# A change to a kernel

A Trainium2 kernel in raw Bass. Each change is traced through the code before it is run; then its result is given, and at the end why.

## The inputs

From the reference program:

~~~python
kernel_name = 'mk_macaron_d1_jaxref_r8_10a83b'
~~~

The reference program's inputs, by name, type and shape:

~~~text
L0_attn_x: float32 [16, 512, 128]
L0_attn_Wq: float32 [128, 128]
L0_attn_bq: float32 [128]
L0_attn_Wk: float32 [128, 128]
L0_attn_bk: float32 [128]
L0_attn_Wv: float32 [128, 128]
L0_attn_bv: float32 [128]
L0_attn_Wo: float32 [128, 128]
L0_attn_bo: float32 [128]
L0_attn_rel_emb: float32 [511, 8]
L0_ffn_ln_gamma: float32 [128]
L0_ffn_ln_beta: float32 [128]
L0_ffn_router_w: float32 [8, 128]
L0_ffn_gate_up_w: float32 [8, 768, 128]
L0_ffn_down_w: float32 [8, 128, 384]
L0_ffn_shared_gate_up_w: float32 [256, 128]
L0_ffn_shared_down_w: float32 [128, 128]
~~~

## The kernel

This version passes the check below. Parts that the changes do not touch are left out, as marked.

~~~python
from contextlib import ExitStack
import numpy as np
import concourse.bass as bass
from concourse import mybir
F32 = mybir.dt.float32
F32R = mybir.dt.float32r
BF16 = mybir.dt.bfloat16
I32 = mybir.dt.int32
U32 = mybir.dt.uint32
ALU = mybir.AluOpType
ACT = mybir.ActivationFunctionType
AX = mybir.AxisListType.X
P = 128
D = 128
B, L = 16, 512
TOK = B * L
NT = TOK // P
JT = L // P
NB = NT // JT
E, FF, SFF = 8, 384, 128
TOPK = 2
FC = FF // P
TR = 2 * P
REG = TOK + TR
ET = (TOPK * TOK) // TR + E
DX = D + 1
NPAD = (TR // P) * E
SPARE = NPAD + (TR // P) * (ET - (TOPK * TOK) // TR)
JP = 2 * JT
H, HD = 16, 8
MAXLEN = 256
LN_EPS = 1e-5
A8 = 8
NQ = L // A8
GT = 16
NG = NQ // GT
RELW = L + NQ - 1
KEYS32 = L // 32
REC = 3 * L
RING = 3
NPAIR = 3
BANKS = 2 * NPAIR
NS = 8
AHEAD = 2
VAT = (5, 13)
XT = 14
class Sems:
    def __init__(self, nc, ctx, prefix):
        self.nc, self.ctx, self.prefix, self.made = nc, ctx, prefix, {}
    def __call__(self, name):
        if name not in self.made:
            self.made[name] = self.ctx.enter_context(self.nc.semaphore(f"{self.prefix}_{name}"))
        return self.made[name]
def wait(eng, *pairs):
    pairs = [(s, v) for s, v in pairs if not (isinstance(v, int) and v <= 0)]
    for _, v in pairs:
        if not isinstance(v, int):
            eng.compute_val(v)
    for s, v in pairs:
        eng.wait_ge(s, v)
class Step:
    def __init__(self, lap, r):
        self.i, self.r = lap, r
    def n(self, off=0):
        return self.i * 4 + (self.r + off)
    def slot(self, off=0, ring=4):
        return (self.r + off) % ring
    def lap(self, off=0):
        return self.i + (self.r + off) // 4
    def pairs(self, off):
        return self.i * 2 + ((self.r + off) // 2 + 1)
    def pair(self, off):
        return (self.r + off) // 2 % 2
    def on(self, off, count):
        return not isinstance(self.i, int) or 0 <= self.n(off) < count
def run_steps(eng, first, last, loop_from, loop_to, emit):
    for s in range(first, loop_from):
        emit(Step(s // 4, s % 4))
    with eng.Fori(loop_from // 4, loop_to // 4) as i:
        for r in range(4):
            emit(Step(i, r))
    for s in range(loop_to, last):
        emit(Step(s // 4, s % 4))
class Chain:
    def __init__(self, eng, sem, base):
        self.eng, self.sem, self.base, self.k = eng, sem, base, 0
    def __call__(self, ins, hold=True):
        ins.then_inc(self.sem, 1)
        self.k += 1
        if hold:
            wait(self.eng, (self.sem, self.base + self.k))
def flat(ap):
    return ap.rearrange("p a b -> p (a b)")
def build(nc, T):
    with ExitStack() as top:
        def sb(ctx, name, shape, dt=F32):
            return ctx.enter_context(nc.sbuf_tensor(name, shape, dt))
        def ps(ctx, name, shape):
            return ctx.enter_context(nc.psum_tensor(name, shape, F32))
        def dram(name, shape):
            return nc.dram_tensor(name, shape, F32).ap()
        XR = sb(top, "residual", [P, NT, D])
# ... lines 103 to 113 left out
        K = dict(nc=nc, T=T, sb=sb, ps=ps, XR=XR, ident=ident, mhalf=mhalf, eps=eps, k1e=k1e, ke2=ke2, gam=gam, bet=bet, xd=xd, yd=yd,
                 rec=rec, otd=otd)
        with nc.semaphore("load_in") as s_in, nc.semaphore("load_c") as s_c, nc.Block() as block:
            @block.sync
            def _(sp):
                xv = T["x"].rearrange("(n p) d -> p n d", p=P)
                for q in range(4):
                    sp.dma_start(XR[:, 16 * q:16 * q + 16, :], xv[:, 16 * q:16 * q + 16, :]).then_inc(s_in, 16)
                sp.wait_ge(s_in, 64)
            @block.scalar
            def _(act):
                act.dma_start(ident[:], T["ident"]).then_inc(s_c, 16)
                act.dma_start(gam[:], T["gamma"]).then_inc(s_c, 16)
                act.dma_start(bet[:], T["beta"]).then_inc(s_c, 16)
                act.wait_ge(s_c, 48)
            @block.vector
            def _(dve):
                for dst, value in ((mhalf, -0.5), (eps, LN_EPS), (k1e, 1.0 + LN_EPS), (ke2, LN_EPS * LN_EPS)):
                    nc.vector.memset(dst[:], value)
        ffn(K, "f1", False)
        attention(K)
        ffn(K, "f2", True)
def ffn(K, tag, last):
    nc, sb = K["nc"], K["sb"]
    with ExitStack() as c:
        R = dict(
            DD=sb(c, tag + "_pdiff", [P, NT]),
# ... lines 141 to 152 left out
def dispatch(K, tag, R, add_attention):
    nc, T, sb, ps, XR, ident, gam, bet, mhalf, k1e, ke2, xd = (
        K[k] for k in ("nc", "T", "sb", "ps", "XR", "ident", "gam", "bet", "mhalf", "k1e", "ke2", "xd"))
    DD, run, Wh, Wl, Wd = (R[k] for k in ("DD", "run", "Wh", "Wl", "Wd"))
    tag = tag + "d"
    WCH = E * 2 * FF // NB
    with ExitStack() as c:
# ... lines 160 to 177 left out
        M = [sb(c, f"{tag}_M{q}", [P, JP, E], BF16) for q in range(2)]
# ... lines 179 to 186 left out
        psR = ps(c, tag + "_psR", [P, L])
# ... lines 188 to 195 left out
        S = Sems(nc, c, tag)
# ... lines 197 to 204 left out
        KA, KC, KD, KE = 8, JT, 18, 8
        NW = 10 + 2 * add_attention
        block = c.enter_context(nc.Block())
        @block.sync
        def _(sp):
            for dst, src in ((rT, "routerT"), (w8, "w8"), (erow, "erow"), (tri, "tri"), (ones, "ones"),
                             (sgT, "shG"), (suT, "shU"), (sdT, "shD")):
                sp.dma_start(dst[:], T[src]).then_inc(s_w, 16)
            sp.dma_start(run[:], T["erow"]).then_inc(s_w, 16)
            sp.dma_start(tid[:], T["tid"]).then_inc(s_w, 16)
            if add_attention:
                sp.dma_start(wo[:], T["WoT"]).then_inc(s_w, 16)
                sp.dma_start(bo[:], T["bo"]).then_inc(s_w, 16)
            sp.dma_start(Wf[:], T["WguT"]).then_inc(s_wf, 16)
            sp.dma_start(Wd[:], T["WdT"]).then_inc(s_wf, 16)
            if add_attention:
                def emit(st_):
                    if st_.on(0, NB):
                        wait(sp, (s_o, st_.n(-3)))
                        sp.dma_start(Os[st_.slot()][:], K["otd"][bass.ds(st_.n(), 1), :, :].rearrange(
                            "a p n -> (a p) n")).then_inc(s_os[st_.slot()], 16)
                run_steps(sp, 0, NB, 4, NB, emit)
            sp.wait_ge(s_wf, 32)
        @block.gpsimd
        def _(pool):
            tt = nc.gpsimd.tensor_tensor
            pool.wait_ge(s_w, 16 * NW)
            def emit(s):
                if s.on(0, NB):
                    wait(pool, (s_A, KA * s.n(1)))
                    tt(ve[:], mv[s.slot()][:, :, 1], k1e[:], ALU.mult).then_inc(s_rs, 1)
                    wait(pool, (s_rs, 3 * s.n() + 1))
                    tt(vf[:], ve[:], ke2[:], ALU.add).then_inc(s_rs, 1)
                    wait(pool, (s_rs, 3 * s.n() + 2), (s_C, KC * s.n(-3)))
                    tt(rs[s.slot()][:], vf[:], mhalf[:], ALU.pow).then_inc(s_rs, 1)
                if s.on(-3, NB):
                    wait(pool, (s_nb, s.n(-2)), (s_id, TOPK * s.n(-2)), (s_E, KE * s.pairs(-3)))
                if s.on(-2, NB):
                    wait(pool, (s_C, KC * s.n(-1)))
                    for k in range(TOPK):
                        nc.gpsimd.tensor_copy(n0[k][s.slot(-2)][:, :, D].bitcast(U32),
                                              tid[:, k, bass.ds(JT * s.n(-2), JT)]).then_inc(s_id, 1)
                if s.on(-3, NB):
                    q = s.slot(-3)
                    for j in range(JT):
                        for k in range(TOPK):
                            at = s.slot(-3, 2) * JT + j
                            pool.indirect_dma_start(
                                xd, bass.IndirectOffsetOnAxis(idx[s.pair(-3)][:, k, at:at + 1], 0),
                                n0[k][q][:, j, :], None).then_inc(s_sc[q], 16)
            run_steps(pool, 0, NB + 3, 4, NB, emit)
            for q in range(4):
                pool.wait_ge(s_sc[q], 16 * TOPK * JT * (NB // 4))
        @block.vector
        def _(dve):
# ... lines 260 to 263 left out
            def bc(col):
                return col.unsqueeze(2).broadcast_to([P, JP, E])
            w8b = w8[:].unsqueeze(1).broadcast_to([P, JP, E])
            def emit(s):
                route = s.r % 2 == 1 and s.on(-3, NB)
                if add_attention and s.on(0, NB):
                    x = XR[:, bass.ds(JT * s.n(), JT), :]
                    wait(dve, (s_o, s.n(1)))
                    tt(x, x, psE[:], ALU.add).then_inc(s_oa, 1)
                    wait(dve, (s_oa, s.n(1)))
# ... lines 274 to 302 left out
                if s.on(-2, NB):
                    wait(dve, (s_sg, s.n(-1)), (s_dn, s.n(-3)))
                    tt(h[s.slot(-2, 2)][:], psU[:], sg[s.slot(-2, 2)][:], ALU.mult).then_inc(s_h, 1)
                if route:
                    m1 = v[:, 3, :]
# ... lines 308 to 311 left out
                    def pick(m, out):
                        ch(nc.vector.reduce_max(m, pr[:], AX))
                        ch(tt(eq[:], pr[:], bc(m), ALU.is_equal))
                        ch(tt(eq[:], eq[:], w8b, ALU.mult))
                        ch(nc.vector.reduce_max(v[:, 5, :], eq[:], AX))
                        ch(tt(out, eq[:], bc(v[:, 5, :]), ALU.is_equal))
# ... lines 318 to 324 left out
                if s.on(-3, NB):
                    x = XR[:, bass.ds(JT * s.n(-3), JT), :]
                    wait(dve, (s_dn, s.n(-2)))
                    nc.vector.scalar_tensor_tensor(out=x, in0=psY[:], scalar=0.5, in1=x,
                                                   op0=ALU.mult, op1=ALU.add).then_inc(s_add, 1)
                if route:
                    ce = Chain(dve, s_E, KE * (s.pairs(-3) - 1))
# ... lines 332 to 342 left out
        def _(act):
            act.wait_ge(s_wf, 32)
            def emit(s):
                if s.r % 2 == 1 and s.on(-3, NB):
                    wait(act, (s_D, KD * (s.pairs(-3) - 1) + 2))
                    nc.scalar.activation(ez[:], z[:], ACT.Exp).then_inc(s_ex, 1)
                if s.on(-1, NB):
                    q = s.slot(-1, 2)
                    wait(act, (s_tp, s.n()), (s_gu, s.n(-2)))
                    nc.scalar.activation(nT[q][:], psT[:], ACT.Identity, bias=bet[:], scale=gam[:]).then_inc(s_nT, 1)
                    q4 = s.slot(-1)
                    wait(act, (s_C, KC * s.n()))
                    nc.scalar.activation(n0[1][q4][:, :, 0:D], n0[0][q4][:, :, 0:D], ACT.Copy).then_inc(s_nb, 1)
                if s.on(-1, NB):
                    wait(act, (s_gu, s.n()), (s_h, s.n(-2)))
                    nc.scalar.activation(sg[q][:], psG[:], ACT.Silu).then_inc(s_sg, 1)
                if s.on(0, NB):
                    w = bass.ds(WCH * s.n(), WCH)
                    nc.scalar.activation(Wh[:, w], Wf[:, w], ACT.Copy).then_inc(s_hi, 1)
            run_steps(act, 0, NB + 2, 4, NB, emit)
        @block.tensor
        def _(pe):
            pe.wait_ge(s_w, 16 * NW)
            pe.wait_ge(s_bf, 2)
            def emit(s):
                if s.on(-1, NB):
                    q4, q = s.slot(-1), s.slot(-1, 2)
                    wait(pe, (s_C, KC * s.n()), (s_nT, s.n(-1)))
                    for j in range(JT):
                        t = nc.tensor.transpose(psT[:, j * P:(j + 1) * P], n0[0][q4][:, j, 0:D], ident[:])
                    t.then_inc(s_tp, 1)
                    wait(pe, (s_nT, s.n()), (s_D, KD * (s.pairs(-1) - 2)))
                    for j in range(JT):
                        at = (q * JT + j) * E
                        t = nc.tensor.matmul(psL[s.pair(-1)][:, at:at + E], nT[q][:, j * P:(j + 1) * P], rT[:],
                                             start=True, stop=True)
                    t.then_inc(s_lg, 1)
                    wait(pe, (s_sg, s.n(-1)), (s_h, s.n(-1)))
                    nc.tensor.matmul(psG[:], sgT[:], nT[q][:], start=True, stop=True)
                    nc.tensor.matmul(psU[:], suT[:], nT[q][:], start=True, stop=True).then_inc(s_gu, 1)
                if s.on(-2, NB):
                    q = s.slot(-2, 2)
                    wait(pe, (s_h, s.n(-1)), (s_add, s.n(-2)))
                    for j in range(JT):
                        t = nc.tensor.matmul(psY[:, j, :], h[q][:, j * P:(j + 1) * P], sdT[:], start=True, stop=True)
                    t.then_inc(s_dn, 1)
                if s.r % 2 == 1 and s.on(-3, NB):
                    m = M[s.pair(-3)]
                    wait(pe, (s_D, KD * s.pairs(-3)), (s_E, KE * (s.pairs(-3) - 1)))
                    nc.tensor.matmul(psR[:, 0:JP * E], trib[:], flat(m[:]), start=True, stop=False,
                                     skip_group_check=True)
                    for j in range(JP):
                        r = nc.tensor.matmul(psR[:, (j + 1) * E:(JP + 1) * E], onesb[:],
                                             m[:, j:j + 1, :].broadcast_to([P, JP - j, E]), start=False,
                                             stop=j == JP - 1, skip_group_check=True)
                    r.then_inc(s_rk, 1)
                if add_attention and s.on(1, NB):
                    oproj(s, 1)
            def oproj(s, off):
                q = s.slot(off)
                wait(pe, (s_os[q], 16 * (s.lap(off) + 1)), (s_oa, s.n(off)))
                nc.tensor.matmul(psE[:], ones[0:1, :], bo[:].unsqueeze(1).broadcast_to([1, JT, D]), start=True,
                                 stop=False, skip_group_check=True)
                for j in range(JT):
                    t = nc.tensor.matmul(psE[:, j, :], Os[q][:, j * P:(j + 1) * P], wo[:], start=False,
                                         stop=j == JT - 1, skip_group_check=True)
                t.then_inc(s_o, 1)
            if add_attention:
                oproj(Step(0, 0), 0)
            run_steps(pe, 0, NB + 2, 8, NB - 4 * add_attention, emit)
def tile_map(K, tag, R):
    nc, T, sb, xd = (K[k] for k in ("nc", "T", "sb", "xd"))
    DD, G1, G2, run, tab = (R[k] for k in ("DD", "G1", "G2", "run", "tab"))
    tag = tag + "m"
    with ExitStack() as c:
        erow = sb(c, tag + "_erow", [P, E])
        part = sb(c, tag + "_part", [P, 1])
# ... lines 420 to 431 left out
        S = Sems(nc, c, tag)
# ... lines 433 to 435 left out
        def _(sp):
            for dst, src in ((erow, "erow"), (part, "part"), (lower, "lower"), (tau, "tau"), (sto, "spareto")):
                sp.dma_start(dst[:], T[src]).then_inc(s_w, 16)
            sp.wait_ge(s_sp, 2)
            sp.dma_start(xd[E * REG:, :].rearrange("(c p) d -> p c d", p=P), spare[:, NPAD:, :]).then_inc(s_x, 16)
            sp.wait_ge(s_x, 16)
        @block.scalar
        def _(act):
            nc.scalar.activation(e2[:], DD[:], ACT.Exp).then_inc(s_a, 1)
        @block.gpsimd
        def _(pool):
            nc.gpsimd.memset(spare[:], 0.0).then_inc(s_sp, 1)
            pool.wait_ge(s_sp, 2)
            pool.wait_ge(s_v, 2 * (TR // P))
            for g in range(TR // P):
                for e in range(E):
                    pool.indirect_dma_start(xd, bass.IndirectOffsetOnAxis(pad[:, g, e:e + 1], 0), spare[:, g * E + e, :],
                                            None                                            ).then_inc(s_p, 16)
            pool.wait_ge(s_p, 16 * E * (TR // P))
        @block.vector
        def _(dve):
            ch = Chain(dve, s_v, 0)
            tt, ts = nc.vector.tensor_tensor, nc.vector.tensor_scalar
            cnt, tf, incl = (a[:, k, :] for k in range(3))
            dve.wait_ge(s_w, 80)
            dve.wait_ge(s_sp, 1)
            nc.vector.tensor_copy(spare[:, :, D].bitcast(U32), sto[:]).then_inc(s_sp, 1)
            for g in range(TR // P):
                ch(ts(a[:, 5, :], run[:], part[:], float(g * P), ALU.add, ALU.add))
                ch(nc.vector.tensor_copy(pad[:, g, :], a[:, 5, :]))
            ch(tt(cnt, run[:], erow[:], ALU.subtract))
            ch(ts(ti[:, 0, :], cnt, float(TR - 1), None, ALU.add))
            ch(ts(ti[:, 1, :], ti[:, 0, :], TR.bit_length() - 1, None, ALU.logical_shift_right))
            ch(nc.vector.tensor_copy(tf, ti[:, 1, :]))
            ch(tt(m[:], lower[:], tf.unsqueeze(1).broadcast_to([P, E, E]), ALU.mult))
            ch(nc.vector.reduce_sum(incl, m[:], AX))
            dve.wait_ge(s_a, 1)
            ch(ts(sh[:], e2[:], 1.0, None, ALU.add))
            ch(nc.vector.reciprocal(G2[:], sh[:]))
            ch(ts(G1[:], G2[:], 0.5, None, ALU.mult))
            ch(tt(G2[:], G1[:], e2[:], ALU.mult))
            ex, nb, ok, t0, t1, t2 = (tv[:, k, :] for k in range(6))
            ch(tt(cm[:], tau[:].unsqueeze(2).broadcast_to([1, ET, E]),
                  incl[0:1, :].unsqueeze(1).broadcast_to([1, ET, E]), ALU.is_ge))
            ch(nc.vector.reduce_sum(ex, cm[:], AX))
            ch(tt(cm[:], cm[:], tf[0:1, :].unsqueeze(1).broadcast_to([1, ET, E]), ALU.mult))
            ch(nc.vector.reduce_sum(nb, cm[:], AX))
            ch(ts(ok, ex, float(E), None, ALU.is_lt))
            ch(tt(t0, ex, ok, ALU.mult))
            ch(nc.vector.tensor_copy(tab[:, 0, :], t0))
            ch(ts(t1, ex, float(REG // TR), None, ALU.mult))
            ch(tt(t2, tau[:], nb, ALU.subtract))
            ch(tt(t1, t1, t2, ALU.add))
            ch(ts(t0, tau[:], float(E * REG // TR - (TOPK * TOK) // TR), None, ALU.add))
            ch(tt(t1, t1, t0, ALU.subtract))
            ch(tt(t1, t1, ok, ALU.mult))
            ch(tt(t2, t1, t0, ALU.add))
            ch(nc.vector.tensor_copy(tab[:, 1, :], t2))
def experts(K, tag, R):
    nc, sb, ps, ident, gam, bet, xd, yd = (K[k] for k in ("nc", "sb", "ps", "ident", "gam", "bet", "xd", "yd"))
    tab, Wh, Wl, Wd = (R[k] for k in ("tab", "Wh", "Wl", "Wd"))
    tag = tag + "x"
    NS = TR // P
    with ExitStack() as c:
# ... lines 500 to 514 left out
        S = Sems(nc, c, tag)
# ... lines 516 to 520 left out
        LOOP = (4, ET - 4)
        def expert(eng, s, off):
            return eng.value_load(tab[0:1, 0, bass.ds(s.n(off), 1)], min_val=0, max_val=E - 1)
        @block.sync
        def _(sp):
            def load(s, off):
                q = s.slot(off)
                row = sp.value_load(tab[0:1, 1, bass.ds(s.n(off), 1)], min_val=0, max_val=(E * REG + (SPARE - NPAD) * P) // TR - 1)
                wait(sp, (s_tx, s.n(off - 3)), (s_to, s.n(off - 3)))
                sp.dma_start(Xs[q][:], xd[bass.ds(row * TR, TR), :].rearrange("(g p) d -> p g d", p=P)
                             ).then_inc(s_ld[q], 16)
            for k in range(2):
                load(Step(0, k), 0)
            def emit(s):
                if s.on(2, ET):
                    load(s, 2)
            run_steps(sp, 0, ET, *LOOP, emit)
        @block.gpsimd
        def _(pool):
            nc.gpsimd.memset(none[:], 0).then_inc(s_no, 1)
            pool.wait_ge(s_no, 1)
            def emit(s):
                if s.on(-2, ET):
                    wait(pool, (s_to, s.n(-1)), (s_y, s.n(-1)))
                if s.on(0, ET):
                    q = s.slot()
                    wait(pool, (s_ld[q], 16 * (s.lap() + 1)), (s_st[q], 16 * NS * s.lap()))
                    col = Xs[q][:, :, D].bitcast(U32)
                    nc.gpsimd.tensor_tensor(to[q][:], col, none[:], ALU.add).then_inc(s_to, 1)
                if s.on(-2, ET):
                    q = s.slot(-2)
                    for g in range(NS):
                        pool.indirect_dma_start(yd, bass.IndirectOffsetOnAxis(to[q][:, g:g + 1], 0), Ys[q][:, g, :],
                                                None).then_inc(s_st[q], 16)
            run_steps(pool, 0, ET + 2, 4, ET, emit)
            for q in range(4):
                pool.wait_ge(s_st[q], 16 * NS * (ET // 4))
        @block.tensor
        def _(pe):
            def tx(s, off):
                q = s.slot(off)
                wait(pe, (s_ld[q], 16 * (s.lap(off) + 1)), (s_xf, s.n(off)))
                for g in range(NS):
                    m = nc.tensor.transpose(psX[:, g, :], Xs[q][:, g, 0:D], ident[:])
                m.then_inc(s_tx, 1)
            tx(Step(0, 0), 0)
            def emit(s):
                if s.on(1, ET):
                    tx(s, 1)
                if s.on(0, ET):
                    q = s.slot(0, 2)
                    wait(pe, (s_hl, 3 * s.n(1)))
                    for k in range(FC):
                        for at, (bank, half) in ((k * P, gate_at[k]), (FF + k * P, up_at[k])):
                            dst = psGU[q][bank][:, half, :]
                            wh, wl = (w[:, at:at + P] for w in (Th[q], Tl[q]))
                            nc.tensor.matmul(dst, wh, Xh[q][:], start=True, stop=False)
                            nc.tensor.matmul(dst, wh, Xl[q][:], start=False, stop=False)
                            m = nc.tensor.matmul(dst, wl, Xh[q][:], start=False, stop=True)
                    m.then_inc(s_gu, 1)
                if s.on(-1, ET):
                    q = s.slot(-1, 2)
                    e = expert(pe, s, -1)
                    wait(pe, (s_h, 2 * s.n()), (s_y, s.n(-1)))
                    for k in range(FC):
                        w = Wd[:, bass.ds(e * FC + k, 1), :].rearrange("p o n -> p (o n)")
                        for g in range(NS):
                            m = nc.tensor.matmul(psY[:, g, :], h[q][:, k, g * P:(g + 1) * P], w,
                                                 start=k == 0 and g == 0, stop=k == FC - 1 and g == NS - 1,
                                                 skip_group_check=True)
                    m.then_inc(s_dn, 1)
            run_steps(pe, 0, ET + 1, *LOOP, emit)
        @block.scalar
        def _(act):
            def xf(s, off):
                wait(act, (s_tx, s.n(off + 1)), (s_hl, 3 * s.n(off - 1)))
                nc.scalar.activation(Xf[s.slot(off, 2)][:], flat(psX[:]), ACT.Identity, bias=bet[:], scale=gam[:]
                                     ).then_inc(s_xf, 1)
            def weights(s, off):
                e = expert(act, s, off)
                nc.scalar.activation(Tl[s.slot(off, 2)][:], Wl[:, bass.ds(e * (2 * FF), 2 * FF)].bitcast(F32),
                                     ACT.Copy).then_inc(s_wl, 1)
            for k in range(2):
                weights(Step(0, k), 0)
            xf(Step(0, 0), 0)
            def emit(s):
                if s.on(1, ET):
                    xf(s, 1)
                if s.on(0, ET):
                    q = s.slot(0, 2)
                    wait(act, (s_gu, s.n(1)), (s_h, 2 * s.n(-1)))
                    nc.scalar.activation(sg[q][:, 0:2, :], psGU[q][0][:], ACT.Silu).then_inc(s_sg, 1)
                    nc.scalar.activation(sg[q][:, 2, :], psGU[q][1][:, 0, :], ACT.Silu).then_inc(s_sg, 1)
                if s.on(2, ET):
                    weights(s, 2)
            run_steps(act, 0, ET, *LOOP, emit)
        @block.vector
        def _(dve):
            def hilo(s, off):
                q = s.slot(off, 2)
                e = expert(dve, s, off)
                wait(dve, (s_xf, s.n(off + 1)), (s_gu, s.n(off - 1)))
                nc.vector.tensor_copy(Xh[q][:], Xf[q][:]).then_inc(s_hl, 1)
                nc.vector.tensor_copy(Th[q][:], Wh[:, bass.ds(e * (2 * FF), 2 * FF)].bitcast(F32)).then_inc(s_hl, 1)
                wait(dve, (s_hl, 3 * s.n(off) + 1))
                nc.vector.tensor_tensor(Xl[q][:], Xf[q][:], Xh[q][:].bitcast(F32), ALU.subtract).then_inc(s_hl, 1)
            hilo(Step(0, 0), 0)
            def emit(s):
                if s.on(-2, ET):
                    q4 = s.slot(-2)
                    wait(dve, (s_dn, s.n(-1)), (s_st[q4], 16 * NS * s.lap(-2)))
                    nc.vector.tensor_copy(Ys[q4][:], psY[:]).then_inc(s_y, 1)
                if s.on(1, ET):
                    hilo(s, 1)
                if s.on(0, ET):
                    q = s.slot(0, 2)
                    wait(dve, (s_sg, 2 * s.n() + 1), (s_dn, s.n(-1)))
                    nc.vector.tensor_tensor(h[q][:, 0:2, :], psGU[q][2][:], sg[q][:, 0:2, :], ALU.mult
                                            ).then_inc(s_h, 1)
                    wait(dve, (s_sg, 2 * s.n(1)))
                    nc.vector.tensor_tensor(h[q][:, 2, :], psGU[q][1][:, 1, :], sg[q][:, 2, :], ALU.mult
                                            ).then_inc(s_h, 1)
            run_steps(dve, 0, ET + 2, 8, ET - 4, emit)
def combine(K, tag, R, last):
    nc, T, sb, ps, XR, ident, mhalf, eps, yd, rec = (
        K[k] for k in ("nc", "T", "sb", "ps", "XR", "ident", "mhalf", "eps", "yd", "rec"))
    G1, G2 = R["G1"], R["G2"]
    tag = tag + "c"
    with ExitStack() as c:
        Y = [sb(c, f"{tag}_Y{q}", [P, TOPK, JT, D]) for q in range(4)]
        S = Sems(nc, c, tag)
# ... lines 652 to 654 left out
        KC, KA = 2 * JT, 2 * JT
# ... lines 656 to 673 left out
        def _(sp):
            if not last:
                for dst, src in ((wq, "WqT"), (wk, "WkT"), (wv, "WvT"), (bq, "bq"), (bk, "bk"), (bv, "bv")):
                    sp.dma_start(dst[:], T[src]).then_inc(s_w, 16)
            yv = yd[0:TOPK * TOK, :].rearrange("(k n p) d -> p k n d", k=TOPK, p=P)
            def load(s, off):
                q = s.slot(off)
                wait(sp, (s_cb, KC * s.n(off - 3)))
                for k in range(TOPK):
                    sp.dma_start(Y[q][:, k, :, :], yv[:, k, bass.ds(JT * s.n(off), JT), :]).then_inc(s_ga[q], 16)
            for k in range(2):
                load(Step(0, k), 0)
            def emit(s):
                if s.on(2, NB):
                    load(s, 2)
                if last and s.on(-1, NB):
                    wait(sp, (s_cb, KC * s.n()))
                    ov = T["out"].rearrange("(n p) d -> p n d", p=P)[:, bass.ds(JT * s.n(-1), JT), :]
                    sp.dma_start(ov, XR[:, bass.ds(JT * s.n(-1), JT), :]).then_inc(s_st[s.slot(-1)], 16)
                if not last and s.on(-3, NB):
                    q, b = s.slot(-3), s.n(-3)
                    wait(sp, (s_f, 3 * s.n(-2)), (s_r, s.n(-2)))
                    sp.dma_start(rec[bass.ds(b, 1), :, :].rearrange("a p n -> (a p) n"), rc[q][:]
                                 ).then_inc(s_st[q], 16)
            run_steps(sp, 0, NB + 3, 4, NB - 4, emit)
            for q in range(4):
                sp.wait_ge(s_st[q], 16 * (NB // 4))
        @block.gpsimd
        def _(pool):
            if last:
                return
            def emit(s):
                if s.on(-1, NB):
                    q = s.slot(-1)
                    wait(pool, (s_A, KA * s.n()))
                    nc.gpsimd.tensor_tensor(ve[:], mv[q][:, :, 1], eps[:], ALU.add).then_inc(s_rs, 1)
                    wait(pool, (s_rs, 2 * s.n(-1) + 1), (s_C, JT * s.n(-3)))
                    nc.gpsimd.tensor_tensor(rs[q][:], ve[:], mhalf[:], ALU.pow).then_inc(s_rs, 1)
            run_steps(pool, 0, NB + 1, 4, NB, emit)
        @block.vector
        def _(dve):
            def emit(s):
                if s.on(-1, NB):
                    q = s.slot(-1)
                    wait(dve, (s_ga[q], 16 * TOPK * (s.lap(-1) + 1)))
                    for k, gate in ((0, G1), (1, G2)):
                        for j in range(JT):
                            t = JT * s.n(-1) + j
                            x = XR[:, bass.ds(t, 1), :].rearrange("p o d -> p (o d)")
                            nc.vector.scalar_tensor_tensor(out=x, in0=Y[q][:, k, j, :], scalar=gate[:, bass.ds(t, 1)],
                                                           in1=x, op0=ALU.mult, op1=ALU.add).then_inc(s_cb, 1)
                        wait(dve, (s_cb, KC * s.n(-1) + JT * (k + 1)))
                if last:
                    return
                if s.on(-1, NB):
                    wait(dve, (s_A, KA * s.n(-1)))
                if s.on(-2, NB):
                    q = s.slot(-2)
                    wait(dve, (s_rs, 2 * s.n(-1)), (s_tp, s.n(-3)))
                    for j in range(JT):
                        nc.vector.tensor_scalar(xn[s.slot(-2, 2)][:, j, :],
                                                flat(XR[:, bass.ds(JT * s.n(-2) + j, 1), :]),
                                                mv[q][:, j, 0:1], rs[q][:, j:j + 1], ALU.subtract, ALU.mult
                                                ).then_inc(s_C, 1)
                if s.on(-1, NB):
                    for j in range(JT):
                        nc.vector.bn_stats(st[:, j, :], flat(XR[:, bass.ds(JT * s.n(-1) + j, 1), :])).then_inc(s_A, 1)
                    wait(dve, (s_A, KA * s.n(-1) + JT))
                if s.on(-3, NB):
                    q, q2 = s.slot(-3), s.slot(-3, 2)
                    wait(dve, (s_f, 3 * s.n(-2)), (s_st[q], 16 * s.lap(-3)))
                    nc.vector.transpose(rc[q][:, 2 * L:3 * L], Vf[q2][:]).then_inc(s_r, 1)
                if s.on(-1, NB):
                    for j in range(JT):
                        nc.vector.bn_aggr(mv[s.slot(-1)][:, j, :], st[:, j, :]).then_inc(s_A, 1)
            run_steps(dve, 0, NB + 3, 8, NB, emit)
# ... lines 750 to 752 left out
        def _(act):
            act.wait_ge(s_w, 96)
            nc.scalar.activation(bks[:], bk[:], ACT.Copy, scale=isq).then_inc(s_bk, 1)
            act.wait_ge(s_bk, 1)
            def emit(s):
                if s.on(-2, NB):
                    q2 = s.slot(-2, 2)
                    wait(act, (s_tp, s.n(-1)), (s_mm, 3 * s.n(-2)))
                    nc.scalar.activation(xT[:], psT[:], ACT.Copy).then_inc(s_xT, 1)
                    q = s.slot(-2)
                    wait(act, (s_r, s.n(-3)), (s_st[q], 16 * s.lap(-2)))
                    r = rc[q]
                    for n, (dst, bias, scale) in enumerate(((r[:, 0:L], bq, 1.0), (r[:, L:2 * L], bks, isq),
                                                            (Vf[q2][:], bv, 1.0))):
                        wait(act, (s_mm, 3 * s.n(-2) + n + 1))
                        nc.scalar.activation(dst, psQ[n][:], ACT.Identity, bias=bias[:], scale=scale
                                             ).then_inc(s_f, 1)
            run_steps(act, 0, NB + 2, 4, NB, emit)
        @block.tensor
        def _(pe):
            pe.wait_ge(s_w, 96)
            def emit(s):
                if s.on(-2, NB):
                    wait(pe, (s_C, JT * s.n(-1)), (s_xT, s.n(-2)))
                    for j in range(JT):
                        m = nc.tensor.transpose(psT[:, j * P:(j + 1) * P], xn[s.slot(-2, 2)][:, j, :], ident[:])
                    m.then_inc(s_tp, 1)
                    wait(pe, (s_xT, s.n(-1)), (s_f, 3 * s.n(-2)))
                    for n, w in enumerate((wq, wk, wv)):
                        nc.tensor.matmul(psQ[n][:], w[:], xT[:], start=True, stop=True).then_inc(s_mm, 1)
            run_steps(pe, 0, NB + 2, 4, NB, emit)
def attention(K):
    nc, T, sb, ps, rec, otd = (K[k] for k in ("nc", "T", "sb", "ps", "rec", "otd"))
    with ExitStack() as c:
        R = sb(c, "rel_windows", [P, RELW])
        mask = sb(c, "mask_block", [P, A8])
        maskp = sb(c, "mask_query", [P, A8])
        sel = sb(c, "sum_select", [P, P])
        KT = [sb(c, f"keys{s}", [P, 2, L]) for s in range(RING)]
        QS = [sb(c, f"queries{s}", [P, 2, A8, NQ]) for s in range(RING)]
        VT = [sb(c, f"values{s}", [P, L]) for s in range(RING)]
        SQ = [sb(c, f"stat{s}", [P, 2, A8, A8]) for s in range(NS)]
        nmx = [sb(c, f"neg_max{s}", [P, 2]) for s in range(NPAIR)]
        Pr = [sb(c, f"probs{s}", [P, 2, L]) for s in range(NPAIR)]
        PT = [sb(c, f"probs_T{s}", [P, KEYS32, GT, 4, A8]) for s in range(2)]
        W = sb(c, "values_diag", [P, 4, KEYS32, 4, HD])
        rs = sb(c, "row_sum", [P, 2, GT])
        rr = sb(c, "row_recip", [P, 2, GT])
        X = sb(c, "recip_spread", [P, GT, A8])
        ri = sb(c, "recip_out", [P, GT, A8])
        OT = [sb(c, f"attn_out{s}", [P, A8, NQ]) for s in range(RING)]
        psS = [ps(c, f"ps_scores{s}", [P, 2, L]) for s in range(NPAIR)]
        psO = ps(c, "ps_out", [P, GT, A8])
        psR = ps(c, "ps_recip", [P, GT, A8])
        S = Sems(nc, c, "att")
        (s_cn, s_ex, s_qk, s_sc, s_mx, s_p, s_tr, s_wz, s_we, s_pv, s_rr, s_x, s_ri, s_o) = (
            S(x) for x in ("consts", "expanded", "qk", "scores", "max", "probs", "transposed", "wzero",
                           "wexp", "pv", "recip", "spread", "recip_out", "out"))
        s_ot = S("out_st")
        s_in = [S(f"qkv_in{s}") for s in range(RING)]
        NIN = 16 * (A8 + 3)
        block = c.enter_context(nc.Block())
        @block.sync
        def _(sp):
            for a in range(A8):
                p0 = 64 + a * HD
                off = L - 1 - (NQ - 1) - NQ * a
                sp.dma_start(R[p0:p0 + HD, :], T["relT"][:, off:off + RELW]).then_inc(s_cn, 16)
            for dst, src in ((mask, "maska"), (maskp, "maskp"), (sel, "sumsel")):
                sp.dma_start(dst[:], T[src]).then_inc(s_cn, 16)
            def load(b):
                q = b % RING
                def halves(at):
                    return rec[b, :, at:at + L].rearrange("(c p) n -> p c n", c=2)
                sp.dma_start(KT[q][0:64, :, :], halves(L)).then_inc(s_in[q], 16)
                sp.dma_start(QS[q][0:64, :, :, :].rearrange("p c a t -> p c (a t)"), halves(0)).then_inc(s_in[q], 16)
                for a in range(A8):
                    p0 = 64 + a * HD
                    src = rec[b, :, a * NQ:(a + 1) * NQ].rearrange("(h d) t -> d h t", d=HD)
                    sp.dma_start(QS[q][p0:p0 + HD, :, :, :].rearrange("p c h t -> p (c h) t"), src).then_inc(s_in[q], 16)
                sp.dma_start(VT[q][:], rec[b, :, 2 * L:3 * L]).then_inc(s_in[q], 16)
            for b in range(RING):
                load(b)
            for b in range(1, B + 1):
                q = (b - 1) % RING
                sp.wait_ge(s_o, b * NG)
                sp.dma_start(otd[b - 1], OT[q][:].rearrange("p a t -> p (a t)")).then_inc(s_ot, 16)
                sp.wait_ge(s_ot, 16 * b)
                if b + 2 < B:
                    sp.wait_ge(s_sc, b * NQ)
                    sp.wait_ge(s_ex, 2 * b * NQ)
                    sp.wait_ge(s_we, 4 * b)
                    load(b + 2)
        @block.gpsimd
        def _(pool):
            pool.wait_ge(s_cn, 16 * (A8 + 3))
            mh = mask[0:64, :].unsqueeze(2).broadcast_to([64, A8, A8]).unsqueeze(1).broadcast_to([64, 2, A8, A8])
            ma = mask[64:128, :].unsqueeze(1).broadcast_to([64, A8, A8]).unsqueeze(1).broadcast_to([64, 2, A8, A8])
            mq = maskp[:].unsqueeze(1).broadcast_to([P, GT, A8])
            def spread(G, built):
                pool.wait_ge(s_ex, 2 * built)
                pool.wait_ge(s_rr, G + 1)
                wait(pool, (s_pv, G))
                nc.gpsimd.tensor_tensor(X[:], rr[:, G % 2, :].unsqueeze(2).broadcast_to([P, GT, A8]), mq, ALU.mult
                                        ).then_inc(s_x, 1)
            for b in range(B):
                q = b % RING
                pool.wait_ge(s_in[q], NIN * (b // RING + 1))
                for t in range(NQ):
                    n = b * NQ + t
                    if n >= NS:
                        pool.wait_ge(s_sc, n - NS + 1)
                    qk = QS[q][0:64, :, :, t].unsqueeze(2).broadcast_to([64, 2, A8, A8])
                    nc.gpsimd.tensor_tensor(SQ[n % NS][0:64], qk, mh, ALU.mult).then_inc(s_ex, 1)
                    qr = QS[q][64:128, :, :, t].unsqueeze(3).broadcast_to([64, 2, A8, A8])
                    nc.gpsimd.tensor_tensor(SQ[n % NS][64:128], qr, ma, ALU.mult).then_inc(s_ex, 1)
                    G = n // GT - 1
                    if t % GT == XT and G >= 0:
                        spread(G, n + 1)
                        pool.wait_ge(s_x, G + 1)
            spread(B * NG - 1, B * NQ)
        @block.tensor
        def _(pe):
            pe.wait_ge(s_cn, 16 * (A8 + 3))
            def values(G, part):
                if part == 0:
                    pe.wait_ge(s_tr, (G + 1) * (GT // 2))
                    wait(pe, (s_o, G))
                    pe.wait_ge(s_we, 4 * (G // NG + 1))
                each = KEYS32 // len(VAT)
                for r in range(part * each, (part + 1) * each):
                    for hh in range(4):
                        nc.tensor.matmul(psO[32 * hh:32 * hh + 32, :, :].rearrange("p t a -> p (t a)"),
                                         W[:, hh, r, :, :].rearrange("p k d -> p (k d)"), PT[G % 2][:, r, :, hh, :],
                                         start=(r == 0), stop=(r == KEYS32 - 1))
                if part == len(VAT) - 1:
                    pe.wait_ge(s_x, G + 1)
                    nc.tensor.matmul(psR[:].rearrange("p t a -> p (t a)"), sel[:],
                                     X[:].rearrange("p t a -> p (t a)"), start=True, stop=True).then_inc(s_pv, 1)
            def keys_part(n, h):
                b, q = n // NQ, n // NQ % RING
                if h == 0:
                    if n % NQ == 0:
                        pe.wait_ge(s_in[q], NIN * (b // RING + 1))
                    pe.wait_ge(s_ex, 2 * (n + 1))
                    wait(pe, (s_p, n - BANKS + 1))
                out = psS[n // 2 % NPAIR][64 * h:64 * h + 64, n % 2, :]
                m = nc.tensor.matmul(out, SQ[n % NS][0:64, h, :, :].rearrange("p h a -> p (h a)"), KT[q][0:64, h, :],
                                     start=True, stop=False)
                if h == 1:
                    m.then_inc(s_qk, 1)
            def rel_part(n, h):
                w0 = NQ - 1 - n % NQ
                if h == 0:
                    pe.wait_ge(s_qk, n + 1)
                out = psS[n // 2 % NPAIR][64 * h:64 * h + 64, n % 2, :]
                m = nc.tensor.matmul(out, SQ[n % NS][64:128, h, :, :].rearrange("p h a -> p (h a)"),
                                     R[64:128, w0:w0 + L], start=False, stop=True)
                if h == 1:
                    m.then_inc(s_sc, 1)
            for n in range(AHEAD):
                for h in range(2):
                    keys_part(n, h)
            for n in range(B * NQ):
                for h in range(2):
                    if n + AHEAD < B * NQ:
                        keys_part(n + AHEAD, h)
                    rel_part(n, h)
                G = n // GT - 1
                if n % GT in VAT and G >= 0:
                    values(G, VAT.index(n % GT))
            for part in range(len(VAT)):
                values(B * NG - 1, part)
        @block.vector
        def _(dve):
            nc.vector.memset(W[:], 0.0).then_inc(s_wz, 1)
            def transpose(U):
                G, pair = U // (GT // 2), U % (GT // 2)
                dve.wait_ge(s_p, 2 * U + 2)
                if pair == 0:
                    wait(dve, (s_pv, G - 1))
                nc.vector.transpose(PT[G % 2][:, :, 2 * pair:2 * pair + 2, :, :].rearrange("p r i h a -> p r (i h a)"),
                                    Pr[U % NPAIR][:].rearrange("p i (r x) -> p r i x", x=32)).then_inc(s_tr, 1)
            def recip(G):
                dve.wait_ge(s_p, GT * (G + 1))
                nc.vector.reciprocal(rr[:, G % 2, :], rs[:, G % 2, :]).then_inc(s_rr, 1)
            def norm(G):
                b, g = G // NG, G % NG
                dve.wait_ge(s_ri, G + 1)
                nc.vector.tensor_tensor(OT[b % RING][:, :, g * GT:(g + 1) * GT].rearrange("p a t -> p t a"), psO[:],
                                        ri[:], ALU.mult).then_inc(s_o, 1)
            for U in range(B * NQ // 2):
                G, pair = U // (GT // 2) - 1, U % (GT // 2)
                dve.wait_ge(s_sc, 2 * U + 2)
                wait(dve, (s_p, 2 * U + 2 - BANKS))
                nc.vector.reduce_max(nmx[U % NPAIR][:], psS[U % NPAIR][:], AX, negate=True).then_inc(s_mx, 1)
                if U >= 1:
                    transpose(U - 1)
                if pair == 0 and G >= 0:
                    recip(G)
                if pair == GT // 2 - 1 and G >= 0:
                    norm(G)
            transpose(B * NQ // 2 - 1)
            recip(B * NG - 1)
            norm(B * NG - 1)
        @block.scalar
        def _(act):
            def spread_out(G):
                wait(act, (s_o, G))
                act.wait_ge(s_pv, G + 1)
                nc.scalar.activation(ri[:], psR[:], ACT.Copy).then_inc(s_ri, 1)
            for n in range(B * NQ):
                b, U, G, tt = n // NQ, n // 2, n // GT, n % GT
                s = U % NPAIR
                if n % 2 == 0:
                    act.wait_ge(s_mx, U + 1)
                    wait(act, (s_tr, U + 1 - NPAIR))
                if tt == 0:
                    wait(act, (s_rr, G - 1))
                nc.scalar.activation(Pr[s][:, n % 2, :], psS[s][:, n % 2, :], ACT.Exp, bias=nmx[s][:, n % 2:n % 2 + 1],
                                     accum_out=rs[:, G % 2, tt:tt + 1]).then_inc(s_p, 1)
                if tt == GT - 2 and G >= 1:
                    spread_out(G - 1)
                k = n % NQ - GT
                if 0 <= k < 4:
                    q = b % RING
                    act.wait_ge(s_wz, 1)
                    wait(act, (s_pv, b * NG))
                    act.wait_ge(s_in[q], NIN * (b // RING + 1))
                    p = slice(32 * k, 32 * k + 32)
                    src = VT[q][p, :].rearrange("p (r hh d) -> p hh r d", hh=4, d=HD)
                    nc.scalar.activation(W[p, :, :, k, :], src, ACT.Copy).then_inc(s_we, 1)
            spread_out(B * NG - 1)
_F = np.float32
def kernel(**inputs):
    import concourse.bacc as _bacc
    from concourse.bass_utils import run_bass_kernel_spmd as _run
    a = {k[3:]: np.asarray(v) for k, v in inputs.items()}
    gu, dn = a["ffn_gate_up_w"], a["ffn_down_w"]
    sgu, sdn = a["ffn_shared_gate_up_w"], a["ffn_shared_down_w"]
    rel = a["attn_rel_emb"]
    rel = np.concatenate([rel[MAXLEN - 1:], rel, np.repeat(rel[-1:], L - 1 - (MAXLEN - 1), axis=0)])
    arrays = {
        "x": a["attn_x"].reshape(TOK, D),
        "ident": np.eye(P, dtype=_F),
        "w8": np.broadcast_to(np.arange(E, 0, -1, dtype=_F), (P, E)),
        "maska": np.concatenate([np.kron(np.eye(A8, dtype=_F), np.ones((HD, 1), _F))] * 2),
        "maskp": np.tile(np.eye(A8, dtype=_F), (H, 1)),
        "sumsel": np.einsum("kK,hH,ad->khaHKd", np.eye(4, dtype=_F), np.eye(4, dtype=_F), np.ones((A8, HD), _F)).reshape(P, P),
        "gamma": a["ffn_ln_gamma"].reshape(D, 1),
        "beta": a["ffn_ln_beta"].reshape(D, 1),
        "routerT": a["ffn_router_w"].T,
        "erow": np.broadcast_to(np.arange(E, dtype=_F) * _F(REG), (P, E)),
        "tri": np.triu(np.ones((P, P), _F), 1),
        "ones": np.ones((P, P), _F),
        "part": np.arange(P, dtype=_F).reshape(P, 1),
        "tid": np.arange(TOPK * TOK, dtype=np.uint32).reshape(TOPK, NT, P).transpose(2, 0, 1),
        "spareto": (TOPK * TOK + np.arange(SPARE * P, dtype=np.uint32)).reshape(SPARE, P).T,
        "lower": np.broadcast_to(np.tril(np.ones((E, E), _F)), (P, E, E)),
        "tau": np.arange(ET, dtype=_F).reshape(1, ET),
        "shG": sgu[:SFF].T, "shU": sgu[SFF:].T, "shD": sdn.T,
        "WguT": gu.reshape(E * 2 * FF, D).T,
        "WdT": dn.transpose(0, 2, 1).reshape(E * FC, P, D).transpose(1, 0, 2),
        "WqT": a["attn_Wq"].T, "WkT": a["attn_Wk"].T, "WvT": a["attn_Wv"].T,
        "bq": a["attn_bq"].reshape(D, 1), "bk": a["attn_bk"].reshape(D, 1), "bv": a["attn_bv"].reshape(D, 1),
        "WoT": a["attn_Wo"].T.reshape(4, 4, HD, D).transpose(1, 0, 2, 3).reshape(D, D),
        "bo": a["attn_bo"].reshape(1, D),
        "relT": rel.T,
    }
    arrays = {f"in_{k}": np.ascontiguousarray(v) for k, v in arrays.items()}
    nc = _bacc.Bacc("TRN2", target_bir_lowering=False, num_devices=1)
    T = {k[3:]: nc.dram_tensor(k, v.shape, U32 if v.dtype == np.uint32 else F32, kind="ExternalInput").ap()
         for k, v in arrays.items()}
    T["out"] = nc.dram_tensor("out", (TOK, D), F32, kind="ExternalOutput").ap()
    build(nc, T)
    r = _run(nc, [arrays], core_ids=[0])
    return r.results[0]["out"].reshape(B, L, D)
~~~

## The check

Each version is built for the chip and then run in the instruction-level simulator with its race detector on. The run must end, and the outputs must be finite and agree with the reference within bounds. A version can fail by a data race, a semaphore race, a deadlock, NaN or inf, wrong values, a read of memory that it has not written, or a refusal by the build. The simulator fills memory that was never written with NaN and refuses most reads of bytes that still belong to an earlier tile. The race detector takes semaphore waits and drains, with what follows from them, as order. Queue order serves between TensorE's matmuls and transposes, except in the row-tile case below; on another engine it does not order a compute instruction's write after an earlier compute instruction's read, whatever the distance. It also counts as data races, when nothing orders them, two engines on one PSUM bank and 32-partition quadrant, reads included; two matmuls from different row tiles of one tiling mode into one bank and quadrant; and two Pool instructions in which different Q7 cores both read or both write the same 16 partitions, the cores being counted from each operand's start partition. A wait on an engine's compute instruction covers its earlier compute instructions. Most reads of SBUF or PSUM bytes last written under another tensor's name are refused, padding included.

## Change 1, to the kernel above

~~~diff
--- before.py
+++ after.py
@@ -42,8 +42,9 @@
 BANKS = 2 * NPAIR
 NS = 8
 AHEAD = 2
-VAT = (5, 13)
+VAT = (5, 9, 13, 17)
 XT = 14
+NORM = (VAT[-1] - GT) // 2 + 2
 class Sems:
     def __init__(self, nc, ctx, prefix):
         self.nc, self.ctx, self.prefix, self.made = nc, ctx, prefix, {}
@@ -795,15 +796,14 @@
         nmx = [sb(c, f"neg_max{s}", [P, 2]) for s in range(NPAIR)]
         Pr = [sb(c, f"probs{s}", [P, 2, L]) for s in range(NPAIR)]
         PT = [sb(c, f"probs_T{s}", [P, KEYS32, GT, 4, A8]) for s in range(2)]
-        W = sb(c, "values_diag", [P, 4, KEYS32, 4, HD])
+        W = [sb(c, f"values_diag{s}", [P, 4, KEYS32, 4, HD]) for s in range(2)]
         rs = sb(c, "row_sum", [P, 2, GT])
         rr = sb(c, "row_recip", [P, 2, GT])
-        X = sb(c, "recip_spread", [P, GT, A8])
+        X = [sb(c, f"recip_spread{s}", [P, GT, A8]) for s in range(2)]
         ri = sb(c, "recip_out", [P, GT, A8])
         OT = [sb(c, f"attn_out{s}", [P, A8, NQ]) for s in range(RING)]
         psS = [ps(c, f"ps_scores{s}", [P, 2, L]) for s in range(NPAIR)]
-        psO = ps(c, "ps_out", [P, GT, A8])
-        psR = ps(c, "ps_recip", [P, GT, A8])
+        psV = [ps(c, f"ps_values{s}", [P, 2, GT, A8]) for s in range(2)]
         S = Sems(nc, c, "att")
         (s_cn, s_ex, s_qk, s_sc, s_mx, s_p, s_tr, s_wz, s_we, s_pv, s_rr, s_x, s_ri, s_o) = (
             S(x) for x in ("consts", "expanded", "qk", "scores", "max", "probs", "transposed", "wzero",
@@ -852,8 +852,8 @@
             def spread(G, built):
                 pool.wait_ge(s_ex, 2 * built)
                 pool.wait_ge(s_rr, G + 1)
-                wait(pool, (s_pv, G))
-                nc.gpsimd.tensor_tensor(X[:], rr[:, G % 2, :].unsqueeze(2).broadcast_to([P, GT, A8]), mq, ALU.mult
+                wait(pool, (s_pv, G - 1))
+                nc.gpsimd.tensor_tensor(X[G % 2][:], rr[:, G % 2, :].unsqueeze(2).broadcast_to([P, GT, A8]), mq, ALU.mult
                                         ).then_inc(s_x, 1)
             for b in range(B):
                 q = b % RING
@@ -877,18 +877,22 @@
             def values(G, part):
                 if part == 0:
                     pe.wait_ge(s_tr, (G + 1) * (GT // 2))
-                    wait(pe, (s_o, G))
+                    wait(pe, (s_o, G - 1))
                     pe.wait_ge(s_we, 4 * (G // NG + 1))
                 each = KEYS32 // len(VAT)
+                w = W[G // NG % 2]
                 for r in range(part * each, (part + 1) * each):
                     for hh in range(4):
-                        nc.tensor.matmul(psO[32 * hh:32 * hh + 32, :, :].rearrange("p t a -> p (t a)"),
-                                         W[:, hh, r, :, :].rearrange("p k d -> p (k d)"), PT[G % 2][:, r, :, hh, :],
+                        nc.tensor.matmul(psV[G % 2][32 * hh:32 * hh + 32, 0, :, :].rearrange("p t a -> p (t a)"),
+                                         w[:, hh, r, :, :].rearrange("p k d -> p (k d)"), PT[G % 2][:, r, :, hh, :],
                                          start=(r == 0), stop=(r == KEYS32 - 1))
                 if part == len(VAT) - 1:
                     pe.wait_ge(s_x, G + 1)
-                    nc.tensor.matmul(psR[:].rearrange("p t a -> p (t a)"), sel[:],
-                                     X[:].rearrange("p t a -> p (t a)"), start=True, stop=True).then_inc(s_pv, 1)
+                    for hh in range(4):
+                        m = nc.tensor.matmul(psV[G % 2][32 * hh:32 * hh + 32, 1, :, :].rearrange("p t a -> p (t a)"),
+                                             sel[:, 32 * hh:32 * hh + 32],
+                                             X[G % 2][:].rearrange("p t a -> p (t a)"), start=True, stop=True)
+                    m.then_inc(s_pv, 1)
             def keys_part(n, h):
                 b, q = n // NQ, n // NQ % RING
                 if h == 0:
@@ -918,14 +922,17 @@
                     if n + AHEAD < B * NQ:
                         keys_part(n + AHEAD, h)
                     rel_part(n, h)
-                G = n // GT - 1
-                if n % GT in VAT and G >= 0:
-                    values(G, VAT.index(n % GT))
-            for part in range(len(VAT)):
-                values(B * NG - 1, part)
+                for part, at in enumerate(VAT):
+                    if (n - at) % GT == 0 and (n - at) // GT >= 1:
+                        values((n - at) // GT - 1, part)
+            for G in range(B * NG - 2, B * NG):
+                for part, at in enumerate(VAT):
+                    if (G + 1) * GT + at >= B * NQ:
+                        values(G, part)
         @block.vector
         def _(dve):
-            nc.vector.memset(W[:], 0.0).then_inc(s_wz, 1)
+            for w in W:
+                nc.vector.memset(w[:], 0.0).then_inc(s_wz, 1)
             def transpose(U):
                 G, pair = U // (GT // 2), U % (GT // 2)
                 dve.wait_ge(s_p, 2 * U + 2)
@@ -939,7 +946,7 @@
             def norm(G):
                 b, g = G // NG, G % NG
                 dve.wait_ge(s_ri, G + 1)
-                nc.vector.tensor_tensor(OT[b % RING][:, :, g * GT:(g + 1) * GT].rearrange("p a t -> p t a"), psO[:],
+                nc.vector.tensor_tensor(OT[b % RING][:, :, g * GT:(g + 1) * GT].rearrange("p a t -> p t a"), psV[G % 2][:, 0, :, :],
                                         ri[:], ALU.mult).then_inc(s_o, 1)
             for U in range(B * NQ // 2):
                 G, pair = U // (GT // 2) - 1, U % (GT // 2)
@@ -950,17 +957,18 @@
                     transpose(U - 1)
                 if pair == 0 and G >= 0:
                     recip(G)
-                if pair == GT // 2 - 1 and G >= 0:
-                    norm(G)
+                if pair == NORM and G >= 1:
+                    norm(G - 1)
             transpose(B * NQ // 2 - 1)
             recip(B * NG - 1)
+            norm(B * NG - 2)
             norm(B * NG - 1)
         @block.scalar
         def _(act):
             def spread_out(G):
                 wait(act, (s_o, G))
                 act.wait_ge(s_pv, G + 1)
-                nc.scalar.activation(ri[:], psR[:], ACT.Copy).then_inc(s_ri, 1)
+                nc.scalar.activation(ri[:], psV[G % 2][:, 1, :, :], ACT.Copy).then_inc(s_ri, 1)
             for n in range(B * NQ):
                 b, U, G, tt = n // NQ, n // 2, n // GT, n % GT
                 s = U % NPAIR
@@ -971,17 +979,18 @@
                     wait(act, (s_rr, G - 1))
                 nc.scalar.activation(Pr[s][:, n % 2, :], psS[s][:, n % 2, :], ACT.Exp, bias=nmx[s][:, n % 2:n % 2 + 1],
                                      accum_out=rs[:, G % 2, tt:tt + 1]).then_inc(s_p, 1)
-                if tt == GT - 2 and G >= 1:
-                    spread_out(G - 1)
-                k = n % NQ - GT
+                if tt == 2 * NORM - 2 and G >= 2:
+                    spread_out(G - 2)
+                k = n % NQ
                 if 0 <= k < 4:
                     q = b % RING
-                    act.wait_ge(s_wz, 1)
-                    wait(act, (s_pv, b * NG))
+                    act.wait_ge(s_wz, 2)
+                    wait(act, (s_pv, (b - 1) * NG))
                     act.wait_ge(s_in[q], NIN * (b // RING + 1))
                     p = slice(32 * k, 32 * k + 32)
                     src = VT[q][p, :].rearrange("p (r hh d) -> p hh r d", hh=4, d=HD)
-                    nc.scalar.activation(W[p, :, :, k, :], src, ACT.Copy).then_inc(s_we, 1)
+                    nc.scalar.activation(W[b % 2][p, :, :, k, :], src, ACT.Copy).then_inc(s_we, 1)
+            spread_out(B * NG - 2)
             spread_out(B * NG - 1)
 _F = np.float32
 def kernel(**inputs):
~~~

### Trace

1. The diff, hunk by hunk.
- Constants: `VAT` becomes (5, 9, 13, 17); `NORM = (17 - 16) // 2 + 2 = 2`; `each = 16 // 4 = 4`.
- Buffers: `W` and `X` doubled; `psO` and `psR` replaced by two tensors `psV` of [P, 2, 16, 8].
- Pool `spread`: waits `s_pv >= G - 1`, writes `X[G % 2]`.
- PE `values`: waits `s_o >= G - 1`, reads `W[G // NG % 2]`, writes `psV[G % 2][.., 0]`; the `sel` matmul becomes four column-tile matmuls into `psV[G % 2][.., 1]`.
- PE schedule: part at `n = 16(G+1) + at`; new tail loop.
- DVE: two memsets on `s_wz`; `norm` reads `psV[G % 2][:, 0]`, moved to pair 2, one group later; extra tail `norm`.
- ACT: `spread_out` reads `psV[G % 2][:, 1]` at `tt == 2`, group `G - 2`; `W` fill at `k = n % NQ`, waits `s_wz >= 2` and `s_pv >= (b-1)*4`; extra tail call.

2. PSUM and SBUF space. Each `psS` is 4 KiB a partition, six banks in all. Each `psV` is 256 fp32 = 1 KiB; two tensors replace two tensors. Do they share a bank? Six aligned banks leave two, and the `ps` helper shows no placement. The Trainium skill does not say how raw tensors are padded. If packed, `psV[0]` and `psV[1]` would share a bank, and PE writes of group G+1 would collide with reads of group G. The base kernel gives evidence: `psO` and `psR` were 512 B each; `spread_out` read `psR` after `s_pv`, `norm` read `psO` after `s_ri`, and PE resumed only after `s_o >= G`, so sharing was harmless there and nothing is proven. This stays open. SBUF grows by 8 KiB (`W`) plus 512 B, on `XR` 32 KiB and roughly 70 KiB of attention tiles: far from the limit.

3. Accumulation bits. The Trainium skill, "PSUM — Partial Sum Buffer", states that a first matmul clears the bits of the whole bank on the quadrants it writes, not the data. The `sel` matmuls (`start=True`) come after `r == 15` with `stop`, in queue order, so half 0 is complete and its data stays. Group G+1 part 0 (n = 16G+37) follows group G part 3 (n = 16G+33), so even two groups are never open together. `sel[:, 32hh:32hh+32]` is [128, 32], the output starts at partition 32hh with 128 columns: the same tile form as the value matmuls, all full-row tiles.

4. PE schedule coverage. For at = 17: n = 33 gives G = 0; n = 1009 gives (1009-17)/16 - 1 = 61; G = 62 would need n = 1025. Parts 0 to 2 of G = 62 run at 1013, 1017, 1021. Tail: G = 62: 1008 + at >= 1024 only for at = 17; G = 63: all four. Every part once, `s_pv` counts in order of G.

5. One bank, three engines. Within `psV[G % 2]`: PE writes, ACT reads after `s_pv >= G + 1`, DVE reads after `s_ri >= G + 1`, which follows the ACT read, and PE rewrites for G+2 after `s_o >= G + 1`, i.e. `norm(G)`. The chain is serial. `ri`: `spread_out(G)` waits `s_o >= G`, the read by `norm(G-1)`; unchanged.

6. Deadlock, steady state. `values(G, 3)` at PE n = 16G+33 needs `s_x >= G+1`, from Pool after building n = 16G+30, which needs `s_sc >= 16G+23`, `s_rr >= G+1` and `s_pv >= G-1`: all earlier. `spread_out(G)` sits after ACT exp 16G+34, which needs `reduce_max` U = 8G+17, `s_sc >= 16G+36`. PE reaches `values(G,3)` after rel 16G+33, having issued keys up to 16G+35, which wait `s_p >= 16G+30`. Fine. `norm(G)` at U = 8G+18 follows `reduce_max` needing `s_sc >= 16G+38`, i.e. rel 16G+37, issued before `values(G+1, 0)`; keys 16G+39 wait `s_p >= 16G+34`, exp 16G+33, before `spread_out`. `transpose(8G+17)` needs exp 16G+35, after `spread_out(G)`, which needs `norm(G-1)`, long done. `values(G+1, 0)` waits `s_tr >= 8G+16`, transpose 8G+15, whose pair-0 predecessor waits `s_pv >= G`. No cycle.

7. `PT` reuse. `transpose` pair 0 of group G waits `s_pv >= G - 1`, group G-2 finished at PE n = 16G+1; the transpose is issued at U = 8G+1 after `s_sc >= 16G+4`. The wait holds and is reachable: `values(G-2, 3)` needs only `s_x`.

8. `X` and `rr`. `X[G % 2]` was last read by the `sel` matmuls of G-2, covered by `s_pv >= G - 1`. Is the `rr[:, G % 2]` write by `recip(G)` ordered after Pool's read in `spread(G-2)`? `recip(G)` is at U = 8G+8; DVE earlier waited `s_pv >= G - 1` at `transpose(8G)`, and that increment followed `pe.wait_ge(s_x, G - 1)`. Closed by that chain. `rs`: `wait(act, (s_rr, G - 1))` unchanged.

9. `W`. Fill for batch b at n = 64b..64b+3 into `W[b % 2]`; last reader is group 4(b-2)+3 = 4b-5, covered by `s_pv >= 4b-4`, finished at PE n = 64b-47. Both memsets are covered by `s_wz >= 2`. `s_wz` has one waiter value, 2; `s_we` counts 4 per batch and PE waits `4(b+1)`. `VT[q]` is reloaded after `s_we >= 4b`, and read after `s_in[q]`.

10. The load chain against the later `norm`. `load(b+2)` follows `sp.wait_ge(s_o, 4b)`: `norm(4b-1)` at U = 32b+10, early in batch b, while batch b+2 is far ahead. Reachable.

11. `OT` reuse. `norm(4b)` writes `OT[b % 3]`, last read by the store of batch b-3. In SP trip b-2 that store is awaited (`s_ot`), then `load(b)` is issued; PE waits `s_in` for batch b at its first keys, and `norm(4b)` follows `s_sc` of batch b. For b = 15: trip 13, 15 < 16, load issued. Ordered. Are `s_in` waits raced? `load(b+2)` into slot (b-1) % 3 follows `s_sc`, `s_ex`, `s_we` of batch b-1, so all three waiters on the earlier value have passed; ACT's wait precedes its `s_we` increments.

12. Tail. ACT in-loop: G = 63, tt = 2 gives `spread_out(61)`; tail 62, 63. DVE in-loop: U = 506, G = 62, `norm(61)`; tail `transpose(511)`, `recip(63)`, `norm(62)`, `norm(63)`. PE tail `values(62,3)` needs `s_x >= 63`, from Pool at n = 1022. `spread_out(62)` needs `s_o >= 62`, met. `values(63,0)` needs `s_tr >= 512`, `s_o >= 62`; `transpose(511)` needs all exps, which precede the ACT tail. Pool `spread(63)` needs `recip(63)`. `s_o` ends at 64, as SP waits.

13. Semaphore waits against increments: `s_pv`, `s_o`, `s_ri`, `s_x` each have one in-order producer, so every value names one instruction. The `then_inc` on the last of four column-tile matmuls is sound: the Trainium skill, "TensorE: Matmul & The Clock Gate", states matmuls end in program order. Lines left out in build, combine, emit, experts, ffn and tile_map do not touch these buffers as printed.

14. Weighing. No certain fault follows from the printed lines. The riskiest new access is the PE write into `psV[G % 2]` with ACT and DVE reading the same bank; it is closed by `wait(pe, (s_o, G - 1))` with `dve.wait_ge(s_ri, G + 1)`. Across parities, `values(G+1, 0)` at n = 16G+37 is unordered with `norm(G)`, which is safe only if the two 1 KiB tensors lie in separate banks; step 2 leaves that open, and a shared bank would give a data race. A smaller risk is a group check on the `sel` matmuls. The forecast is a pass.

Verdict before the run: it passes the check (chance of passing: 66 in 100).

### Result

The version passed the check. It also gave the right result on a Trainium2 chip.

## Why change 1 passed

A near version failed with a data race:

~~~text
PsumBankConflict: PSUM bank conflict (core 0): DVE READ(ps_out) and the earlier PE WRITE(ps_out) both use PSUM bank 6, partitions 0-31, and nothing orders them: the earlier instruction is PE instruction #2517 and engine DVE is only synchronized with PE instructions through #2504.
Prior Instruction I-9503 :  PE Matmult out=[dt.float32@ps_out_set+128:[[256, 32], [1, 128]]] in=[dt.float32@probs_T1_set+1536:[[8192, 128], [32, 16], [1, 8]], dt.float32@values_diag0_set+96:[[2048, 128], [1, 32]]] start_tensor_calc=False stop_tensor_calc=False tile_size=(128, 32) tile_position=(0, 0) 
[cut]
~~~

From that version to this one (the hunks that bear on the fault; 2 others are left out):

~~~diff
--- before.py
+++ after.py
@@ -804,6 +804,5 @@
         OT = [sb(c, f"attn_out{s}", [P, A8, NQ]) for s in range(RING)]
         psS = [ps(c, f"ps_scores{s}", [P, 2, L]) for s in range(NPAIR)]
-        psO = ps(c, "ps_out", [P, 2, GT, A8])
-        psR = ps(c, "ps_recip", [P, 2, GT, A8])
+        psV = [ps(c, f"ps_values{s}", [P, 2, GT, A8]) for s in range(2)]
         S = Sems(nc, c, "att")
         (s_cn, s_ex, s_qk, s_sc, s_mx, s_p, s_tr, s_wz, s_we, s_pv, s_rr, s_x, s_ri, s_o) = (
@@ -885,5 +884,5 @@
                 for r in range(part * each, (part + 1) * each):
                     for hh in range(4):
-                        nc.tensor.matmul(psO[32 * hh:32 * hh + 32, G % 2, :, :].rearrange("p t a -> p (t a)"),
+                        nc.tensor.matmul(psV[G % 2][32 * hh:32 * hh + 32, 0, :, :].rearrange("p t a -> p (t a)"),
                                          w[:, hh, r, :, :].rearrange("p k d -> p (k d)"), PT[G % 2][:, r, :, hh, :],
                                          start=(r == 0), stop=(r == KEYS32 - 1))
@@ -948,5 +947,5 @@
                 b, g = G // NG, G % NG
                 dve.wait_ge(s_ri, G + 1)
-                nc.vector.tensor_tensor(OT[b % RING][:, :, g * GT:(g + 1) * GT].rearrange("p a t -> p t a"), psO[:, G % 2, :, :],
+                nc.vector.tensor_tensor(OT[b % RING][:, :, g * GT:(g + 1) * GT].rearrange("p a t -> p t a"), psV[G % 2][:, 0, :, :],
                                         ri[:], ALU.mult).then_inc(s_o, 1)
             for U in range(B * NQ // 2):
~~~

The weak place is the PSUM bank under the value matmuls. `values(G + 1, 0)` waits only for `s_o >= G`, which is `norm(G - 1)`, so it runs unordered with `norm(G)`. The Trainium skill, "PSUM — Partial Sum Buffer", states that two engines collide on one bank and quadrant even at different columns.

The near version kept both parities in `psO = ps(c, "ps_out", [P, 2, GT, A8])`, in bank 6. The message's matmul writes `ps_out_set+128` (parity 1) from `probs_T1_set+1536` (r = 1536/512 = 3) and `values_diag0_set+96` (hh = 0). It is likely in `values(1, 0)`, racing `norm(0)` on parity 0. Number 2517 is 13 past 2504, which fits the 13th matmul of that part.

`psV = [ps(c, f"ps_values{s}", [P, 2, GT, A8]) for s in range(2)]` gives each parity its own tensor. No printed line places them; the pass under the bank check shows separate banks. Within one tensor the order is serial: `s_pv >= G + 1`, ACT read, `s_ri >= G + 1`, DVE read, then `wait(pe, (s_o, G - 1))` two groups later. The original kernel had one `psO`, guarded by `wait(pe, (s_o, G))`. The chip run also gave the right result.

The trace in hindsight. The forecast was right. Steps 5 and 14 decided it: step 5 closed the order inside one `psV`, and step 14 named the unordered pair, `values(G+1, 0)` against `norm(G)`, that the near version likely failed on.

Step 2 is false in "roughly 70 KiB of attention tiles". They total 131,156 bytes, about 128 KiB, before the change (`PT` alone is 64 KiB) and 139,860 after.

Step 14 rested on a guess that the two `psV` tensors get separate banks, left open in step 2; the pass settles it for this build. The doubt about a group check on the `sel` matmuls is settled too: the version passed the check, the simulator run included.

To carry over. When a PSUM output is double-buffered and the producer's wait is loosened by one group, check that the two parities lie in different banks. Two halves of one small tensor share a bank, and a write to one half collides with another engine's read of the other on the same quadrant when nothing orders them.
